# A change to a kernel

A Trainium2 kernel in Tile. Each change is traced through the code before it is run; then its result is given, and at the end why.

## The inputs

From the reference program:

~~~python
kernel_name = 'mk_gnn_ffn_d4_gnn_r16_cf23c2'
~~~

The reference program's inputs, by name, type and shape:

~~~text
x: float32 [625, 512]
src: int32 [10000]
dst: int32 [10000]
edge_weight: float32 [10000]
L0_gnn_W: float32 [512, 512]
L0_gnn_b: float32 [512]
L0_ffn_ln1_g: float32 [512]
L0_ffn_ln1_b: float32 [512]
L0_ffn_Wq: float32 [512, 512]
L0_ffn_bq: float32 [512]
L0_ffn_Wk: float32 [512, 512]
L0_ffn_bk: float32 [512]
L0_ffn_Wv: float32 [512, 512]
L0_ffn_bv: float32 [512]
L0_ffn_Wo: float32 [512, 512]
L0_ffn_bo: float32 [512]
L0_ffn_gate_W: float32 [512, 8]
L0_ffn_gate_b: float32 [8]
L0_ffn_W1: float32 [8, 512, 2048]
L0_ffn_b1: float32 [8, 2048]
L0_ffn_W2: float32 [8, 2048, 512]
L0_ffn_b2: float32 [8, 512]
L1_gnn_W: float32 [512, 512]
L1_gnn_b: float32 [512]
L1_ffn_ln_g: float32 [512]
L1_ffn_ln_b: float32 [512]
L1_ffn_wg_group: float32 [512, 4]
L1_ffn_wg_inner: float32 [4, 512, 8]
L1_ffn_W1: float32 [4, 8, 512, 128]
L1_ffn_b1: float32 [4, 8, 128]
L1_ffn_W2: float32 [4, 8, 128, 512]
L1_ffn_b2: float32 [4, 8, 512]
L1_ffn_gln_g: float32 [4, 512]
L1_ffn_gln_b: float32 [4, 512]
L2_gnn_gate_W: float32 [512, 4]
L2_gnn_gate_b: float32 [4]
L2_gnn_Wl: float32 [4, 2, 512, 512]
L2_gnn_bl: float32 [4, 2, 512]
L2_gnn_Wr: float32 [4, 2, 512, 512]
L2_ffn_W_ih: float32 [4, 2048, 512]
L2_ffn_W_hh: float32 [4, 2048, 512]
L2_ffn_b_ih: float32 [4, 2048]
L2_ffn_b_hh: float32 [4, 2048]
L2_ffn_W_sel: float32 [4, 1536]
L2_ffn_b_sel: float32 [4]
L3_gnn_W1: float32 [512, 1024]
L3_gnn_b1: float32 [1024]
L3_gnn_W2: float32 [1024, 512]
L3_gnn_b2: float32 [512]
L3_ffn_pos_w: float32 [512, 1, 3]
L3_ffn_pos_b: float32 [512]
L3_ffn_qkv_w: float32 [1536, 512]
L3_ffn_qkv_b: float32 [1536]
L3_ffn_wo_w: float32 [512, 512]
L3_ffn_wo_b: float32 [512]
~~~

## The kernel

This version passes the check below. Parts that the changes do not touch are left out, as marked.

~~~python
from contextlib import ExitStack
import concourse.bass as bass
import concourse.tile as tile
from concourse import mybir
from concourse.bass import ds
from concourse._compat import with_exitstack
F32 = mybir.dt.float32
F16 = mybir.dt.float16
F32R = mybir.dt.float32r
BF16 = mybir.dt.bfloat16
I32 = mybir.dt.int32
U32 = mybir.dt.uint32
# ... lines 13 to 17 left out
PSUM = bass.MemoryType.PSUM
# ... lines 19 to 24 left out
EC = EDGES // P
# ... lines 26 to 37 left out
GAP = 11
# ... lines 39 to 42 left out
class Ctx:
    def __init__(self, tc, ins, out, stack):
# ... lines 45 to 63 left out
        self.late = self.keep.tile([1, 1], I32, name="late_edges")
# ... lines 65 to 141 left out
    def feature_major(self, ps, dst, src, copy=None):
        nc = self.nc
        for t in range(NT):
# ... lines 145 to 148 left out
            to, of = dst[:, :, t * P:(t + 1) * P], pt[:, :KC * P].rearrange("p (k n) -> p k n", k=KC)
            copy(to, of) if copy else self.copy(t, to, of)
# ... lines 151 to 155 left out
    def top8(self, values, n, pool):
        nc = self.nc
        mx = pool.tile([P, n, 8], F32, name="top_v")
        at = pool.tile([P, n, 8], U32, name="top_i")
        for i in range(n):
            nc.vector.max(mx[:, i], values[:, i])
            nc.vector.max_index(at[:, i], mx[:, i], values[:, i])
        atf = pool.tile([P, n, 8], F32, name="top_f")
        nc.vector.tensor_copy(atf, at)
        return mx, atf
# ... lines 166 to 230 left out
    def attention(self, qT, kT, v, wo, scale, topk, finish):
# ... lines 232 to 234 left out
        with ExitStack() as st:
# ... lines 236 to 320 left out
            def project():
# ... lines 322 to 327 left out
                state["late"] = t, out
            n = len(turns)
            qk(0)
            for i in range(n + 3):
                late = state.pop("late", None)
# ... lines 333 to 343 left out
                if late:
                    finish(*late)
                if i + 1 < n:
                    qk(i + 1)
def graph_and_L0_gnn(C):
    nc, tc, I = C.nc, C.tc, C.ins
    W0, W1 = 512, N - 512
    with ExitStack() as st:
        E = st.enter_context
        pool = E(tc.tile_pool(name="g", bufs=1))
        T = lambda shape, name, dtype=F32: pool.tile(shape, dtype, name=name)
# ... lines 355 to 384 left out
        late = T([P, EC], "late")
        nc.vector.memset(late, 0.0)
        nc.gpsimd.memset(parts, 0.0)
        def sort(t):
# ... lines 389 to 398 left out
            def decode():
                nc.vector.scalar_tensor_tensor(late, left[0], 0.5, late, op0=ALU.is_ge, op1=ALU.add)
# ... lines 401 to 435 left out
        with ExitStack() as st2:
# ... lines 437 to 464 left out
            nlate, some = T([P, 1], "nlate"), C.late
            nc.vector.reduce_sum(nlate, late, axis=AX.X)
# ... lines 467 to 470 left out
        with tc.If(number > 0):
            with ExitStack() as st2:
# ... lines 473 to 476 left out
                nc.vector.scalar_tensor_tensor(source, ef[:, 0], 1.0, late, op0=ALU.add, op1=ALU.mult)
# ... lines 478 to 513 left out
        def targets(n0, w_):
            pr = ps.tile([128, 512], F32, name="pt")
            for s in range(NT):
                nc.tensor.matmul(pr[:P, :w_], C.ones[:P, :P], count[:, s, n0:n0 + w_],
                                 start=s == 0, stop=s == NT - 1)
            nc.scalar.copy(drow[:, n0:n0 + w_], pr[:P, :w_])
# ... lines 520 to 560 left out
def L0_exact(C, count, dcol, xn, w, bias):
    nc, tc = C.nc, C.tc
    with ExitStack() as st:
# ... lines 564 to 571 left out
        for t in range(NT):
            dg = C.small.tile([P, P], F32, name="junk")
            nc.vector.tensor_scalar(dg, C.ident[:P, :P], scol[:, t:t + 1], None, op0=ALU.mult)
            pr = ps.tile([128, 512], F32, name="pt")
            nc.tensor.matmul(pr[:P, :P], C.ones[:P, :P], dg, start=True, stop=True)
            nc.scalar.copy(srow[:, t * P:(t + 1) * P], pr[:P, :P])
# ... lines 578 to 587 left out
def L0_ffn(C):
    nc, tc, I = C.nc, C.tc, C.ins
# ... lines 590 to 593 left out
    with ExitStack() as st:
# ... lines 595 to 662 left out
        late = pool.tile([P, NT], F32, name="late")
        most = pool.tile([1, 1], I32, name="most")
        with ExitStack() as st2:
            E2 = st2.enter_context
            rpool = E2(tc.tile_pool(name="a_r", bufs=1))
            R = lambda shape, name: rpool.tile(shape, F32, name=name)
# ... lines 669 to 676 left out
            to = rpool.tile([P, NT], U32, name="to")
# ... lines 678 to 696 left out
            with tc.tile_pool(name="a_ps3", bufs=2, space=PSUM) as ps, tc.tile_pool(name="a_at", bufs=1) as work:
# ... lines 698 to 704 left out
                pr = pool.tile([P, NT, E8], F32, name="probs")
                nc.vector.tensor_tensor(pr, pg, gb[:P, None, :].to_broadcast([P, NT, E8]), ALU.add)
                mx = pool.tile([P, NT], F32, name="gmax")
                nc.vector.reduce_max(mx, pr, axis=AX.X)
                nc.vector.tensor_tensor(pr, pr, mx[:, :, None].to_broadcast([P, NT, E8]), ALU.subtract)
                nc.scalar.activation(pr, pr, AF.Exp)
                nc.vector.reduce_sum(mx, pr, axis=AX.X)
                nc.vector.reciprocal(mx, mx)
                nc.vector.tensor_tensor(pr, pr, mx[:, :, None].to_broadcast([P, NT, E8]), ALU.mult)
                tv, tf = C.top8(pr, NT, pool)
# ... lines 715 to 726 left out
                nc.vector.tensor_scalar(late, rk, float(SLOTS), None, op0=ALU.is_ge)
                nc.vector.scalar_tensor_tensor(slot, tf[:, :, 0], float(SLOTS), rk, op0=ALU.mult, op1=ALU.add)
                nc.vector.tensor_sub(beyond, beyond, slot)
                nc.vector.tensor_mul(beyond, beyond, late)
                nc.vector.tensor_add(slot, slot, beyond)
                nc.vector.tensor_copy(to, slot)
# ... lines 733 to 748 left out
                nc.vector.tensor_mul(mx, gv, late)
                nc.vector.tensor_tensor(sel, oh, mx[:, :, None].to_broadcast([P, NT, E8]), ALU.mult)
# ... lines 751 to 805 left out
            def take():
                for t in range(NT):
                    nc.gpsimd.indirect_dma_start(out=yt[:, t], out_offset=None, in_=made[:, :],
                                                 in_offset=bass.IndirectOffsetOnAxis(ap=to[:, t:t + 1], axis=0))
# ... lines 810 to 874 left out
    nc, tc, I = C.nc, C.tc, C.ins
# ... lines 876 to 900 left out
def L1_ffn(C):
    nc, tc, I = C.nc, C.tc, C.ins
    G, EX, NG = 4, 8, 5
    ALL, AT = G * EX, 10
    W = lambda name: I["L1_ffn_" + name]
    with ExitStack() as st:
        E = st.enter_context
        pool = E(tc.tile_pool(name="c", bufs=1))
        R = lambda shape, name: pool.tile(shape, F32, name=name)
# ... lines 910 to 939 left out
        lg = pool.tile([P, NT, NG, EX], F32, name="lg")
        nc.vector.memset(lg, FAR)
# ... lines 942 to 953 left out
        before = R([P, P], "before")
# ... lines 955 to 964 left out
        to = pool.tile([P, 4, NT], U32, name="to")
# ... lines 966 to 972 left out
        with tc.tile_pool(name="c_ps", bufs=2, space=PSUM) as ps, tc.tile_pool(name="c_x", bufs=1) as xpool:
# ... lines 974 to 979 left out
            for t in range(NT):
                pg = ps.tile([P, G], F32, name="pg", bufs=1)
                C.linear(pg, xT, t, wg)
                nc.vector.tensor_copy(lg[:, t, G, :G], pg)
                pi = ps.tile([P, G * EX], F32, name="pi", bufs=1)
                C.linear(pi, zT, t, wi.rearrange("p k g e -> p k (g e)"))
                nc.vector.tensor_copy(lg[:, t, :G].rearrange("p g e -> p (g e)"), pi)
            b1 = C.columns(pool, ps, W("b1").rearrange("g e h -> (g e) h"), ALL, "b1")
            n = NT * NG
            tv, tf = C.top8(lg.rearrange("p t g e -> p (t g) e"), n, pool)
# ... lines 990 to 1062 left out
            late, lj, slot = R([P, 4, NT], "late"), R([P, 2, NT], "lj"), R([P, 4, NT], "slot")
            nc.vector.tensor_scalar(late, rk, float(SLOTS), None, op0=ALU.is_ge)
            nc.vector.tensor_tensor(lj, late[:, :2], late[:, 2:], ALU.max)
# ... lines 1066 to 1071 left out
            nc.vector.tensor_mul(late[:, 2:], slot[:, 2:], lj)
            nc.vector.tensor_sub(slot[:, 2:], slot[:, 2:], late[:, 2:])
            nc.vector.tensor_copy(to, slot)
            nc.vector.tensor_tensor(score[:, :2], score[:, :2], lj, ALU.max)
            nc.vector.tensor_mul(late[:, 2:], score[:, 2:], lj)
            nc.vector.tensor_sub(score[:, 2:], score[:, 2:], late[:, 2:])
# ... lines 1078 to 1126 left out
        def take(j):
            rows[j] = [work.tile([P, NT, D], F32, name=f"r{i}", bufs=1) for i in range(2)]
            upto = DENSE + (ALL - EX * (1 - j)) * SLOTS
            for t in range(NT):
                for i in range(2):
                    nc.gpsimd.indirect_dma_start(out=rows[j][i][:, t], out_offset=None, in_=made[:upto, :],
                                                 in_offset=bass.IndirectOffsetOnAxis(ap=to[:, 2 * i + j, t:t + 1], axis=0))
# ... lines 1134 to 1172 left out
def L1_late(C, zT, tf, ss, b1, made):
    nc, tc = C.nc, C.tc
    G, EX = 4, 8
# ... lines 1176 to 1205 left out
def late_edges(C):
    return C.nc.values_load(C.late, min_val=0, max_val=EDGES, skip_runtime_bounds_check_because="a number of edges")
def L2_gnn(C):
    nc, tc, I = C.nc, C.tc, C.ins
    EX = 4
    W = lambda name: I["L2_gnn_" + name]
    icol = C.cols["icol"]
    with ExitStack() as st:
# ... lines 1214 to 1220 left out
        with tc.tile_pool(name="d_ps", bufs=2, space=PSUM) as ps, tc.tile_pool(name="d_parts", bufs=1) as first:
# ... lines 1222 to 1235 left out
            pr = pool.tile([P, NT, 8], F32, name="probs")
            nc.vector.memset(pr, -1.0)
            p4 = pool.tile([P, NT, EX], F32, name="p4")
            nc.vector.tensor_tensor(p4, pg, gb[:P, None, :].to_broadcast([P, NT, EX]), ALU.add)
        mx = pool.tile([P, NT], F32, name="gmax")
        nc.vector.reduce_max(mx, p4, axis=AX.X)
        nc.vector.tensor_tensor(p4, p4, mx[:, :, None].to_broadcast([P, NT, EX]), ALU.subtract)
        nc.scalar.activation(p4, p4, AF.Exp)
        nc.vector.reduce_sum(mx, p4, axis=AX.X)
        nc.vector.reciprocal(mx, mx)
        nc.vector.tensor_tensor(pr[:, :, :EX], p4, mx[:, :, None].to_broadcast([P, NT, EX]), ALU.mult)
        tv, tf = C.top8(pr, NT, pool)
# ... lines 1248 to 1256 left out
        for e in range(EX):
            wl, wr = (C.weight(W(n)[e, 0].rearrange("(k p) n -> p k n", p=128), KC) for n in ("Wl", "Wr"))
            hT = work.tile([128, KC, N], F32, name="hT")
            for c in range(KC):
# ... lines 1261 to 1266 left out
                if e == 0 and c == 1:
                    late = late_edges(C)
                    with tc.If(late > 0):
# ... lines 1270 to 1329 left out
def L2_ffn(C):
    nc, tc, I = C.nc, C.tc, C.ins
    S = 4
# ... lines 1333 to 1339 left out
    with ExitStack() as st:
# ... lines 1341 to 1351 left out
        def split(raw, e, g, s):
            if g == 3:
                to = lambda i: aside[:, 3 * e + s - 1, i]
            else:
                to = lambda i: wp[e][:, s, i, :, g]
            part = lambda i: to(i).rearrange("p j (u r) -> p u j r", r=32)
            left = raw.rearrange("p (u j r) -> p u j r", u=4, j=4)
            if g == 2:
                nc.vector.tensor_scalar_mul(raw, raw, 2.0)
            nc.scalar.copy(part(0), left)
            nc.vector.tensor_tensor(left, left, part(0), ALU.subtract)
            nc.scalar.copy(part(1), left)
            nc.vector.tensor_tensor(part(2), left, part(1), ALU.subtract)
# ... lines 1365 to 1369 left out
        with ExitStack() as st2:
# ... lines 1371 to 1462 left out
            def share(e, i, n0, n):
# ... lines 1464 to 1468 left out
                to = drive[at, n0 + 1:n0 + 1 + n]
                nc.vector.tensor_tensor(to, pg[at, :n], to, ALU.add)
# ... lines 1471 to 1492 left out
            for e in range(S):
                for r, g in enumerate(TURNS):
# ... lines 1495 to 1510 left out
                    for n0, n in HALVES if whole else ((0, BEFORE),):
                        gt = pgt.tile([128, HALVES[0][1], 4], F32, name="gt")
                        for s in range(4):
# ... lines 1514 to 1525 left out
                            if pieces and (s % 2 or (whole and s)):
                                split(*pieces.pop(0))
                            if s == 2 or (not whole and s != 1 and e == S - 1):
                                turned()
                        if g == 0:
                            waiting.append((lambda a=(g, gt, n0, n): driven(*a),))
                        elif whole:
                            waiting.append((lambda a=(g, gt, n0, n): driven(*a), lambda a=(e, 1, n0, n): share(*a),
                                            lambda a=(n0, n): bent(*a), lambda a=(e, 0, n0, n): share(*a))
                                           + ((lambda a=n0: bases(a),) if e == S - 1 else ()))
                        nc.sync.dma_start(gx[e, g, :, n0 * 4:(n0 + n) * 4], gt[:, :n].rearrange("p n c -> p (n c)"))
                        if not n0:
                            nc.gpsimd.tensor_copy(begun[0][:, e * 4 + g], gt[:, :STEPS])
                    assert not pieces
                    for a, _, s in made_o:
                        nc.sync.dma_start(parts_o[a][:, 3 * s - 3:3 * s], aside[:, 3 * a + s - 1])
                    if taken == len(halves) and not o0:
                        st4.close()
                        last = E(tc.tile_pool(name="e_wo", bufs=1, side="right"))
                        for a in range(S):
                            o0.append(last.tile([128, D], F32, name=f"o0{a}"))
                            load_whh(o0[a].rearrange("p (k n) -> p k n", k=1), a, 3, 0, 1)
            while waiting:
                turned()
            load(4 * S + 3)
            outer = C.outer
        hist = E(tc.tile_pool(name="e_hist2", bufs=1, side="right")).tile([128, HELD, KC], F32, name="hist")
        begin = C.dram.tile([128, 2 * P + 1, KC], F32, name="hist_begin")
        state = st1.enter_context(tc.tile_pool(name="e_state", bufs=1))
        with tc.tile_pool(name="e_ps3", bufs=1, space=PSUM) as ps:
            recurrence(C, state, ps, wp, (o0, ob, parts_o), wsel, gx, xl, xv, (hist, begin), xTd, W("WihT"), bias, ORDER, begun)
        st1.close()
        C.open_mid("left")
        nc.sync.dma_start(C.x[:, NT - 1], x4d)
        kept.append(C.x[:, NT - 1])
        with tc.tile_pool(name="e_ps4", bufs=3, space=PSUM) as ps, tc.tile_pool(name="e_begin", bufs=1) as of:
            first = of.tile([128, 2 * P + 1, KC], F32, name="hist_first")
            nc.sync.dma_start(first, begin)
            for t in (2, 3, 4, 0, 1):
                pt = ps.tile([P, D], F32, name="pt")
                at, n0 = (first, t * P + 1) if t < 2 else (hist, (t * P + 1) % HELD)
                for s in range(KC):
                    nc.tensor.transpose(pt[:, s * 128:(s + 1) * 128], at[:, n0:n0 + P, s], C.ident)
                if t < NT - 1:
                    nc.scalar.copy(C.x[:, t], kept[t])
                    kept[t] = C.x[:, t]
                nc.vector.tensor_add(C.x[:, t], kept[t], pt)
                C.seen(t, fresh=t == 2)
    outer.close()
def recurrence(C, pool, ps, wp, wo, wsel, gx, xl, xv, hists, xTd, wih, bias, order, begun):
    nc, tc = C.nc, C.tc
    S = 4
    hist, begin = hists
    o0, ob, parts_o = wo
    t_ = lambda shape, name, dtype=F32: pool.tile(shape, dtype, name=name)
    gxb = [begun[0]] + [t_([128, S * 4, STEPS, 4], f"gxb{i}") for i in range(1, DEEP)]
    xlb = [begun[1]] + [t_([1, S, STEPS + 1], f"xlb{i}") for i in range(1, DEEP)]
    xvb = [begun[2]] + [t_([S, S, STEPS + 1], f"xvb{i}") for i in range(1, DEEP)]
    xrow = t_([1, 8], "xrow")
    gl, gm, gi = t_([S, 8], "gl"), t_([S, 8], "gm"), t_([S, 8], "gi", U32)
    left = t_([128, KC, 4 * GAP + 1], "left")
    hT, r1, r2 = (left[:, :, k * GAP] for k in (2, 3, 4))
    upper = left.bitcast(BF16)[:, :, 1::2]
    wide = slice(2 * GAP, 4 * GAP + 1)
    col = t_([128, 16, 3 * GAP + 1], "col")
    ga, go = t_([128, 12], "ga"), t_([128, 4], "go")
    seq, cs, so = t_([128, 3, 8], "seq"), t_([128, 8], "cs"), t_([128, 4], "so")
    cell_c = cs[:, 1::2]
    th = t_([128, 4], "th")
    mx, ix = t_([S, 8], "mx"), t_([S, 8], "ix", U32)
    pa = ps.tile([128, 256], F32, name="pa")
    pbl = ps.tile([128, 256], F32, name="pb")
    pb, lg = pbl[:, :128], pbl[0:S, 128:136]
    po = ps.tile([128, 128], F32, name="po")
    acc = ps.tile([128, 512], F32, name="acc")
    later = acc[:, :BEHIND]
    wslot, xslot = t_([128, 128], "wslot"), t_([128, BEHIND], "xslot")
    stage = t_([128, BEHIND, 4], "stage")
    nc.vector.memset(left, 0.0)
    nc.vector.memset(seq, 0.0)
    for t in (pa, pbl, po, acc):
        nc.vector.memset(t, 0.0)
    nc.vector.memset(xrow, FAR)
    nc.vector.memset(gl, FAR)
# ... lines 1610 to 1617 stand in the diff
    late, early = range(nums[0], nums[len(late)]), range(nums[len(late)], nums[-1] + 1)
    for k in ("cl", "go", "ga0", "ce"):
        sem[k] = nc.alloc_semaphore(f"lstm_{k}")
    loaded = [nc.alloc_semaphore(f"lstm_dma{i}") for i in range(DEEP)]
    slot, used, out, kept, whole, put_by = (nc.alloc_semaphore(f"lstm_{k}") for k in ("slot", "used", "out", "kept", "whole", "put_by"))
    free = [[nc.alloc_semaphore(f"lstm_free_{k}{i}") for k in ("dve", "act")] for i in range(DEEP)]
    def fetch(b):
        at = b % DEEP
        yield nc.sync.dma_start(gxb[at].rearrange("p a u c -> p a (u c)"),
                                gx[:, :, :, b * STEPS * 4:(b + 1) * STEPS * 4].rearrange("s q p f -> p (s q) f"))
        yield nc.sync.dma_start(xvb[at], xv[:, :, b * STEPS:(b + 1) * STEPS + 1])
        yield nc.sync.dma_start(xlb[at], xl[:, b * STEPS:(b + 1) * STEPS + 1].rearrange("(o i) n -> o i n", o=1))
    def there(engine, b):
        if b:
            engine.wait_ge(loaded[b % DEEP], 48 * (b // DEEP + (b % DEEP > 0)))
    nc.scalar.activation(th[0:1, 0:1], C.ones[0:1, 0:1], AF.Tanh)
    with tc.tile_critical():
        with nc.Block() as block:
            @block.sync
            def _(sync):
                def block_of(b):
                    if b >= DEEP:
                        for f in free[b % DEEP]:
                            sync.wait_ge(f, b // DEEP)
                    if b * STEPS >= BEFORE:
                        sync.wait_ge(kept, 32 * 8 * ((b * STEPS - BEFORE) // BEHIND + 1))
                    for d in fetch(b):
                        d.then_inc(loaded[b % DEEP], 16)
                        yield
                def bring(j):
                    c, e, g, s, k = LATER[j]
                    q = order[g]
                    nc.sync.dma_start(wslot, wih[e, k * 128:(k + 1) * 128, q * 512 + s * 128:q * 512 + (s + 1) * 128]).then_inc(slot, 16)
                    n0 = BEFORE + c * BEHIND
                    nc.sync.dma_start(xslot, xTd[k, :, n0:n0 + BEHIND]).then_inc(slot, 16)
                def put(j):
                    c, e, g, s, k = LATER[j]
                    n0 = BEFORE + c * BEHIND
                    for p in (0, 64):
                        nc.sync.dma_start(gx[e, g, p:p + 64, n0 * 4:(n0 + BEHIND) * 4],
                                          stage[p:p + 64].rearrange("p n c -> p (n c)")).then_inc(kept, 16)
                        yield
                for e in range(S):
                    nc.sync.dma_start(lo[e], parts_o[e][:, 8 if e else 0:]).then_inc(whole, 16)
                bring(0)
                sync.sem_inc(slot)
                after = list(block_of(1)) and list(block_of(2)) and []
                for n in range(N - 1):
                    sync.wait_ge(used, n + 1)
                    if n + 1 < len(LATER):
                        bring(n + 1)
                    b, u = divmod(n, STEPS)
                    if u == 1 and 0 < b < BLOCKS - 2:
                        after.append(block_of(b + 2))
                    if n == PUT_BY:
                        nc.sync.dma_start(begin, hist[:, :2 * P + 1]).then_inc(put_by, 16)
                    if after and next(after[0], True):
                        after.pop(0)
                    if n % 4 == 3 and n < len(LATER):
                        sync.wait_ge(out, (n + 1) // 2)
                    if n % 16 == 15 and n < len(LATER):
                        after.insert(0, put(n))
                    sync.sem_inc(slot, 1 if n + 1 < len(LATER) else 33)
            @block.gpsimd
            def _(pool):
                with pool.Fori(0, N):
                    pool.wait_ge(sem["lg"], 1)
                    pool.sem_clear(late)
                    for k in ("go", "ga0", "cl"):
                        pool.sem_inc(sem[k])
                    pool.wait_ge(sem["ga"], 1)
# ... lines 1689 to 1695 stand in the diff
                body = lambda k: nc.body(name(k), valid_engines=[ET.PE])
                cell = pe.alloc_register("lstm_cell")
                guess = pe.alloc_register("lstm_guess")
                def logits():
                    pe.wait_ge(sem["c"], 1)
                    for s in range(KC):
                        pe.matmul(lg, cs[:, 2 * s + 1:2 * s + 2].to_broadcast([128, S]), wsel[:, 1, s], start=s == 0, stop=False)
                    pe.wait_ge(sem["x"], 1)
                    pe.matmul(lg, ones, xrow, start=False, stop=False)
                    pe.wait_ge(sem["h"], 1)
                    for s in range(KC):
                        m = pe.matmul(lg, hT[:, s:s + 1].to_broadcast([128, S]), wsel[:, 0, s], start=False, stop=s == KC - 1)
                    m.then_inc(sem["lg"])
                def gates(e, out, gs, k):
                    s, i = divmod(k, 3)
                    for j in range(4):
                        m = pe.matmul(out[32 * j:32 * j + 2 * GAP + 1], upper[:, s, wide],
                                      wp[e][:, s, i, j, gs[0]:gs[1]].rearrange("p g n -> p (g n)"), start=k == 0, stop=k == 11,
                                      skip_group_check=True)
                        yield m
                def opened(e, ss):
                    for s in ss:
                        for i in range(3 if s else 1):
                            for j in range(4):
                                to = po[32 * j:32 * j + 2 * GAP + 1]
                                if s:
                                    m = pe.matmul(to, upper[:, s, wide], of(e, 3 * s - 3 + i)[:, j], start=False,
                                                  stop=s == 3 and i == 2, skip_group_check=True)
                                else:
                                    m = pe.matmul(to.rearrange("p (u r) -> p u r", r=32), left[:, 0, :2 * GAP + 1],
                                                  o0[e].rearrange("p (u j r) -> p j u r", u=4, j=4)[:, j],
                                                  start=True, stop=False, skip_group_check=True)
                    return m
                def tree(reg, k, to):
                    pe.br_lt(reg, 2, on_true=name(k + "01"), on_false=name(k + "23"))
                    with body(k + "01"):
                        pe.br_lt(reg, 1, on_true=name(to(0)), on_false=name(to(1)))
                    yield
                    with body(k + "23"):
                        pe.br_lt(reg, 3, on_true=name(to(2)), on_false=name(to(3)))
                    yield
                def guessed(e):
                    with body(f"guess{e}"):
                        logits()
                        pe.br(name(f"first{e}"))
                    with body(f"first{e}"):
                        opened(e, (0,))
                        pe.wait_ge(sem["hb"], 1)
                        for k in range(10):
                            list(gates(e, pa, (0, 2), k))
                        pe.wait_ge(sem["ix"], 1)
                        pe.reg_load(cell, ix[0:1, 0:1])
                        pe.br_eq(cell, e, on_true=name(f"rest{e}"), on_false=name("missed"))
                    with body(f"rest{e}"):
                        pe.wait_ge(sem["cl"], 1).then_inc(sem["cl"], -1)
                        for k in (10, 11):
                            ms = list(gates(e, pa, (0, 2), k))
                        ms[-1].then_inc(sem["a"])
                        for k in range(12):
                            ms = list(gates(e, pb, (2, 3), k))
                            if k == 5:
                                pe.wait_ge(sem["g"], 1)
                                pe.reg_load(guess, gi[e:e + 1, 0:1])
                        ms[-1].then_inc(sem["b"])
                        pe.wait_ge(whole, 16 * S)
                        opened(e, (1,))
                        pe.sem_inc(slot, -33)
                        opened(e, (2, 3)).then_inc(sem["o"])
                        pe.wait_ge(slot, 33)
                        pe.matmul(later, wslot, xslot, start=False, stop=True, skip_group_check=True).then_inc(used)
                        pe.br(name("next"))
                pe.wait_ge(sem["g"], 1)
                pe.reg_load(guess, gi[0:1, 0:1])
                pe.sem_inc(slot, 33)
                with pe.Fori(0, N):
                    for half in enumerate(tree(guess, "guess", lambda e: f"guess{e}")):
                        for e in (2 * half[0], 2 * half[0] + 1):
                            guessed(e)
                    with body("missed"):
                        again = tree(cell, "again", lambda e: f"first{e}")
                        next(again)
                    next(again)
                    nc.switch_bb(name("next"))
            @block.scalar
            def _(act):
                for n in range(N):
                    b, u = divmod(n, STEPS)
                    if not u:
                        there(act, b)
                    act.wait_ge(sem["ga0"], 1).then_inc(sem["ga0"], -1)
                    act.copy(xrow[:, :S], xlb[b % DEEP][:, :, u + 1]).then_inc(sem["x"])
                    if n == HELD:
                        act.wait_ge(put_by, 16)
                    m = act.copy(hist[:, n % HELD], hT)
                    if u == STEPS - 1 and b < BLOCKS - DEEP:
                        m.then_inc(free[b % DEEP][1])
                    act.wait_ge(sem["ga"], 1)
                    act.activation(seq[:, 0:2, 1::2], ga[:, :8].rearrange("p (g s) -> p g s", g=2), AF.Sigmoid).then_inc(sem["if"])
                    act.wait_ge(sem["ga"], 2)
                    act.activation(seq[:, 2, 0::2], ga[:, 8:], AF.Tanh, scale=0.5).then_inc(sem["ifg"])
                    act.wait_ge(sem["c"], 1)
                    act.activation(th, cell_c, AF.Tanh).then_inc(sem["th"])
                    act.wait_ge(sem["ao"], 1)
                    act.activation(so, go, AF.Sigmoid).then_inc(sem["so"])
                    if n < len(LATER) and n % 4 == 3:
                        c, e, g, s, k = LATER[n]
                        if n >= 16 and s == 0:
                            act.wait_ge(kept, 32 * (n // 16))
                        act.wait_ge(used, n + 1)
                        q = (e * 4 + order[g]) * 4 + s
                        act.activation(stage[:, :, s], later, AF.Identity, bias=bias[:, q:q + 1]).then_inc(out)
                        act.wait_ge(out, 2 * (n // 4) + 1)
                        act.activation(later, C.ones[:, 0:1].to_broadcast([128, BEHIND]), AF.Copy, scale=0.0).then_inc(out)
            @block.vector
            def _(dve):
                wait = lambda k, n=1: dve.wait_ge(sem[k], n)
                dve.memset(gi.bitcast(F32), 0.0).then_inc(sem["g"])
                dve.tensor_copy(xrow[:, :S], xlb[0][:, :, 0]).then_inc(sem["x"])
                dve.memset(cs, 0.0).then_inc(sem["c"])
                dve.memset(th, 0.0).then_inc(sem["th"])
                wait("th")
                dve.memset(so, 0.0).then_inc(sem["so"])
                def head(b, u):
                    gxs = gxb[b % DEEP].rearrange("p (e g) u c -> p e g u c", e=S)
                    wait("so")
                    dve.tensor_tensor(hT, th, so, ALU.mult).then_inc(sem["h"])
                    wait("h")
                    dve.tensor_tensor(r1, hT, upper[:, :, 2 * GAP], ALU.subtract).then_inc(sem["r"])
                    wait("r")
# ... lines 1825 to 1834 stand in the diff
                    wait("gm")
                    dve.max_index(gi, gm, gl).then_inc(sem["g"])
                    wait("ix")
# ... lines 1838 to 1859 stand in the diff
                for b in range(BLOCKS):
                    there(dve, b)
                    if not b:
                        head(0, 0)
                    with dve.Fori(int(not b), STEPS) as u:
                        tail()
                        head(b, u)
                    if b < BLOCKS - DEEP:
                        dve.sem_inc(free[b % DEEP][0])
                tail()
                wait("so")
                dve.tensor_tensor(hist[:, N % HELD], th, so, ALU.mult)
        nc.gpsimd.drain()
        for k in list(sem.values()) + loaded + sum(free, []) + [slot, used, out, kept, whole, put_by]:
            nc.gpsimd.sem_clear(k)
def L3_gnn(C):
    nc, tc, I = C.nc, C.tc, C.ins
    W = lambda name: I["L3_gnn_" + name]
    K2 = 8
    with ExitStack() as st:
        E = st.enter_context
        pool = E(tc.tile_pool(name="f", bufs=1))
        ps = E(tc.tile_pool(name="f_ps", bufs=2, space=PSUM))
        count = C.load_graph(pool, "count")
        trow = C.graph_row(pool, "trow")
        m = pool.tile([P, NT, N], F32R, name="m_whole")
        gain = pool.tile([P, NT], F32, name="gain")
        nc.vector.tensor_copy(gain, C.cols["tcol"])
        for t in range(NT):
            C.whole(m[:, t], count[:, t], t, True)
        xn = pool.tile([P, NT, D], F32, name="xn")
        C.normed(xn)
        part = lambda n, j: (W(n)[:, j * 512:(j + 1) * 512] if n == "W1" else W(n)[j * 512:(j + 1) * 512, :]
                             ).rearrange("(k p) n -> p k n", p=128)
        w1 = [C.weight(part("W1", j), KC, xn[0:1, NT - 1, 0:1]) for j in range(2)]
        w2 = [C.weight(part("W2", 0), KC, xn[0:1, NT - 1, 0:1])]
        aT = pool.tile([128, KC, N], F32, name="aT")
        parts = [pool.tile([P, NT, D], F32R, name=f"xn_{k}") for k in ("hi", "lo")]
        for t in range(NT):
            C.halves(parts[0][:, t], parts[1][:, t], xn[:, t], C.cols["tcol"][:, t:t + 1])
        C.aggregate_T(ps, aT, m, parts, trow)
        b1 = C.columns(pool, ps, W("b1").rearrange("(c p) -> c p", p=128), K2, "b1")
        b2 = C.row_bcast(pool, W("b2"), D, "b2")
        hT = pool.tile([128, K2, N], F32, name="hT")
        for j in range(2):
            for c in range(4):
                for n0, w in HALVES:
                    ph = ps.tile([128, 512], F32, name="pa")
                    C.linear_T(ph[:, :w], aT, n0, w, w1[j], c)
                    nc.scalar.activation(hT[:, j * 4 + c, n0:n0 + w], ph[:, :w], AF.Relu,
                                         bias=b1[:, j * 4 + c:j * 4 + c + 1])
            if j == 0:
                late = late_edges(C)
                with tc.If(late > 0):
                    L3_exact(C, part, xn, count, trow, b1, b2, ps)
                    nc.vector.memset(gain, 0.0)
                    nc.vector.memset(b2, 0.0)
        w2.append(C.weight(part("W2", 1), KC))
        hw = [pool.tile([P, NT, D], F32R, name=f"hw_{k}") for k in ("hi", "lo")]
        for t in range(NT):
            po = ps.tile([P, D], F32, name="po")
            C.linear(po, hT[:, 0:4], t, w2[0], stop=False)
            C.linear(po, hT[:, 4:8], t, w2[1], start=False)
            C.halves(hw[0][:, t], hw[1][:, t], po, C.cols["tcol"][:, t:t + 1])
        for t in range(NT):
            po = ps.tile([P, D], F32, name="po")
            for i in range(2):
                C.aggregate(po, m, t, hw[i], start=not i, stop=i == 1)
            y = pool.tile([P, D], F32, name="y", bufs=2)
            nc.vector.scalar_tensor_tensor(y, po, gain[:, t:t + 1], b2[:P], op0=ALU.mult, op1=ALU.add)
            nc.vector.scalar_tensor_tensor(C.x[:, t], y, 0.0, C.x[:, t], op0=ALU.max, op1=ALU.add)
            C.seen(t)
def L3_exact(C, part, xn, count, trow, b1, b2, ps):
    nc, tc = C.nc, C.tc
    tcol = C.cols["tcol"]
    with tc.tile_pool(name="fx", bufs=1) as pool:
        tsq = pool.tile([P, NT], F32, name="fx_tsq")
        nc.vector.tensor_mul(tsq, tcol, tcol)
        for t in range(NT):
            C.symmetric(count, t, count, tsq, tcol, trow[:P])
# ... lines 1940 to 1967 left out
    nc, tc, I = C.nc, C.tc, C.ins
# ... lines 1969 to 2057 left out
~~~

## The check

Each version is built for the chip and then run in the instruction-level simulator with its race detector on. The run must end, and the outputs must be finite and agree with the reference within bounds. A version can fail by a data race, a semaphore race, a deadlock, NaN or inf, wrong values, a read of memory that it has not written, or a refusal by the build. The simulator fills memory that was never written with NaN and refuses most reads of bytes that still belong to an earlier tile. Tile gives a tile its slot at its first write; tiles of one tag take their slots in the order in which the code first writes them, while other ready work may be reordered; a deadlock over slots is found when the kernel is built.

## Change 1, to the kernel above

~~~diff
--- before.py
+++ after.py
@@ -1610,8 +1610,8 @@
     ones = C.ones[0:1, 0:S]
     lo = [t_([128, 9 if not e else 1, 4, 128], f"o_rest{e}", BF16) for e in range(S)]
     of = lambda e, q: lo[0][:, q] if not e else ob[e][:, q] if q < 8 else lo[e][:, 0]
-    late = "g x a ta b tb ga if ifg o to ao pr c so th".split()
-    early = "lg mx ix gl gm gs h r hb".split()
+    late = "g x a ta b tb ga if ifg o to ao c so th".split()
+    early = "lg mx ix gl gm h r hb".split()
     sem = {k: nc.alloc_semaphore(f"lstm_{k}") for k in late + early}
     nums = [getattr(v, "num", v) for v in sem.values()]
     assert nums == list(range(nums[0], nums[0] + len(nums))), nums
@@ -1689,7 +1689,7 @@
                     pool.sem_clear(early)
                     pool.sem_inc(sem["ce"])
                     pool.wait_ge(sem["if"], 1)
-                    pool.tensor_tensor(seq[:, 2, 1::2], seq[:, 1, 1::2], cell_c, ALU.mult).then_inc(sem["pr"])
+                    pool.tensor_tensor(seq[:, 2, 1::2], seq[:, 1, 1::2], cell_c, ALU.mult).then_inc(sem["ifg"])
             @block.tensor
             def _(pe):
                 name = lambda k: f"lstm_pe_{k}"
@@ -1825,10 +1825,10 @@
                     dve.tensor_tensor(r2, r1, upper[:, :, 3 * GAP], ALU.subtract).then_inc(sem["hb"])
                     wait("lg")
                     dve.max(mx, lg).then_inc(sem["mx"])
+                    wait("mx")
+                    dve.max_index(ix, mx, lg).then_inc(sem["ix"])
                     dve.scalar_tensor_tensor(gl[:, :S], lg[:, :S], KEPT, xvb[b % DEEP][:, :, ds(u + 1, 1)].rearrange("p i u -> p (i u)"),
                                              op0=ALU.mult, op1=ALU.add).then_inc(sem["gl"])
-                    wait("mx")
-                    dve.max_index(ix, mx, lg).then_inc(sem["ix"])
                     wait("gl")
                     dve.max(gm, gl).then_inc(sem["gm"])
                     wait("go").then_inc(sem["go"], -1)
@@ -1838,22 +1838,20 @@
                     cell = nc.values_load(ix[0:1, 0:1], engines=(ET.DVE,), min_val=0, max_val=S - 1,
                                           skip_runtime_bounds_check_because="the argmax of four")
                     dve.tensor_copy(col[:, :, 3 * GAP], gxs[:, ds(cell, 1), :, ds(u, 1), :].rearrange("p a g u c -> p (a g) (u c)")
-                                    ).then_inc(sem["gs"])
+                                    ).then_inc(sem["ta"])
                 def tail():
-                    wait("gs")
                     wait("a")
                     dve.transpose(col[:, :8, :32], pa.rearrange("p (b r) -> p b r", r=32)).then_inc(sem["ta"])
-                    wait("ta")
+                    wait("ta", 2)
                     dve.reduce_sum(ga[:, :8], col[:, :8, ::GAP], axis=AX.X).then_inc(sem["ga"])
+                    wait("ce").then_inc(sem["ce"], -1)
                     wait("b")
                     dve.transpose(col[:, 8:12, :32], pb.rearrange("p (b r) -> p b r", r=32)).then_inc(sem["tb"])
                     wait("tb")
                     dve.reduce_sum(ga[:, 8:], col[:, 8:12, ::GAP], axis=AX.X).then_inc(sem["ga"])
-                    wait("ce").then_inc(sem["ce"], -1)
                     wait("o")
                     dve.transpose(col[:, 12:, :32], po.rearrange("p (s r) -> p s r", r=32)).then_inc(sem["to"])
-                    wait("pr")
-                    wait("ifg")
+                    wait("ifg", 2)
                     dve.tensor_tensor_scan(cs, seq[:, 0], seq[:, 2], 0.0, op0=ALU.mult, op1=ALU.add).then_inc(sem["c"])
                     wait("to")
                     dve.reduce_sum(go, col[:, 12:, ::GAP], axis=AX.X).then_inc(sem["ao"])
~~~

### Trace

1. The hunks, in order.
- Hunk 1: `late` loses "pr", `early` loses "gs". `late` has 14 names and `early` has 9. It touches allocation and the two cleared ranges.
- Hunk 2: the Pool product into `seq[:, 2, 1::2]` increments "ifg" instead of "pr".
- Hunk 3: `wait("mx")` and `dve.max_index(ix, mx, lg)` move ahead of the `scalar_tensor_tensor` into `gl`. It touches `mx`, `ix`, `lg` (PSUM tile `pbl`), "mx", "ix", "gl".
- Hunk 4: the copy into `col[:, :, 3 * GAP]` increments "ta" instead of "gs"; `wait("gs")` goes; `wait("ta")` becomes 2; the "ce" wait moves ahead of `wait("b")`; `wait("pr")` and `wait("ifg")` become `wait("ifg", 2)`.

2. Allocation. The ranges are built from `nums[len(late)]`, evaluated before `late` is rebound, so they cover 14 and 9 semaphores. In the printed lines, `sem["pr"]` and `sem["gs"]` occur only on removed lines. The final clear walks `sem.values()`. No name dangles.

3. The Pool cycle per step n: wait lg ≥ 1, clear `late`, raise go, ga0, cl, wait ga ≥ 1, clear `early`, raise ce, wait if ≥ 1, product. "ta" sits in `late`; "gs" sat in `early`. Is the new "ta" increment of the copy ordered after the clear of `late`? In `head`, `wait("go").then_inc(sem["go"], -1)` stands before the copy, and Pool raises go only after `pool.sem_clear(late)`. The "g" increment of the passing code hangs behind the same wait, one instruction earlier. The copy's increment cannot be wiped.

4. Values of "ta". Step 0: starts 0, clear gives 0, copy in `head(0, 0)` gives 1, transpose in `tail` gives 2, `wait("ta", 2)` passes. Step 1: the clear needs lg(1), which needs `pe.wait_ge(sem["h"], 1)`, raised in `head(1)`, issued after the `wait("ta", 2)` of `tail(0)`; h was cleared with `early` in step 0. So the clear follows the wait. A middle step repeats 2, 0, 1, 2. Last step N-1: `head` gives 1, the final `tail()` gives 2. Could stale 2 satisfy the wait? The DVE passed go of the same step, so the clear is behind it. Only both increments reach 2; the value 1 has no waiter.

5. Dropping `wait("gs")` leaves the copy and the first transpose back to back with only `wait("a")` between. Do they share bytes? `col` is [128, 16, 34], as 3·11+1 = 34. The copy writes column 33; the transpose writes columns 0 to 31. Disjoint. The first reader, `reduce_sum(ga[:, :8], col[:, :8, ::GAP])`, reads columns 0, 11, 22, 33. The Trainium skill, "VectorE: DVE Perf Modes", states that a same-engine read after write needs a semaphore. `wait("ta", 2)` supplies it for both writers. The later reductions over `col[:, 8:12]` and `col[:, 12:]` also read column 33 and are issued behind that wait.

6. The release of `gxb`: `dve.sem_inc(free[b % DEEP][0])` follows the last `head` of a block directly, before and after the change. The removed `wait("gs")` stood in the next `tail`, after that increment, so it never guarded it. Nothing is lost here.

7. Was "gs" needed to order the copy before the clear of `early`? Its name is gone, so no increment meets that clear. The other `early` increments (lg, mx, ix, gl, gm, h, r, hb) are each waited on by the DVE or PE before ga(n) can rise: hb and ix by the PE before "a", the rest in `head`.

8. Values of "ifg". Step 0: clear 0; ACT's Tanh into `seq[:, 2, 0::2]` after ga ≥ 2 gives one; Pool's product after if ≥ 1 gives one, in either order; total 2. The scan reads `seq[:, 0]` and `seq[:, 2]`. The sigmoid that writes `seq[:, 0:2, 1::2]` precedes "if", which precedes the product, so it is covered through Pool's increment. Both increments follow ga(n), hence go(n), hence the clear. The next clear needs lg(n+1), after h(n+1), after the DVE's `wait("ifg", 2)`. The product reads `cell_c`; the scan overwrites `cs` only after the product's completion increment. Two engines raise one semaphore, but the sole waiter asks for the full count, so one pair of increments alone meets it. The same holds for step N-1.

9. Hunk 3. `max_index(ix, mx, lg)` still follows `wait("mx")`. The write of `gl` now comes after it; `wait("gl")` still precedes `dve.max(gm, gl)`. Both read `lg` on one engine.

10. Can the earlier "ix" free the PE to write `pbl` while the `gl` instruction still reads `lg`? After `pe.wait_ge(sem["ix"], 1)` the PE waits cl, runs `gates(e, pa, (0, 2), k)` for k = 10, 11, raises "a", then writes `pb = pbl[:, :128]`. `pbl` is 256 fp32, 1 KiB, one bank; `lg` is partitions 0 to 3, columns 128 to 135; the matmul with j = 0 writes partitions 0 to 22. Same bank, same quadrant.

11. What ordered them before? In the passing code the `gl` instruction was issued before `max_index`, and "ix" rose on completion of the later one; the DVE queue is strict FIFO per the Trainium skill, "PSUM — Partial Sum Buffer". Now "ix" rises before the `gl` instruction completes. Waits on the PE before its first `pb` write: ix, then cl. Pool raises cl after lg alone. `pe.wait_ge(sem["g"], 1)`, which does follow gl through gm, comes only at `k == 5`, after six rounds, 24 matmuls into `pb`. So k = 0 to 5 writes into the bank have no order with the DVE read of `lg`.

12. The bytes are disjoint: columns 0 to 127 against 128 to 131. The same page states that a TensorE write and a VectorE read on one bank and quadrant collide even at disjoint columns, returning wrong data. The k = 0 matmul has `start=True`, which clears bits but no data, so `lg` values themselves survive. The margin in time is eight `pa` matmuls against one small DVE instruction; no semaphore holds it. The gap exists at step 0 and at every step through N-1.

13. The moved "ce" wait. ce comes from Pool after ga ≥ 1, raised by the reduction just above the wait; no cycle forms. It still precedes every `early` increment of `head(n+1)`. ce runs 0, 1, 0 each step.

14. Weighing. The merged counters "ta" and "ifg" close in steps 3 to 8, with no deadlock or ambiguous wait. One fault remains: the unordered DVE read of `lg` against the PE writes of `pb` in one PSUM bank and quadrant, present from step 0. The uncertainty is whether the detector flags disjoint columns of one bank; the check lists bank conflicts among data races. The forecast is a failure by that conflict.

Verdict before the run: it fails with a data race (chance of passing: 35 in 100).

### Result

The version failed with a data race.

~~~text
PsumBankConflict: PSUM bank conflict (core 0): PE WRITE(pb_19048) and the earlier DVE READ(pb_19048) both use PSUM bank 5, partitions 0-31, and nothing orders them: the earlier instruction is DVE instruction #1756 and engine PE is only synchronized with DVE instructions through #1755.
Prior Instruction I-30058 : DVE TensorScalarPtr out=[dt.float32@gl_19034_set:[[8, 4], [1, 4]]] in=[dt.float32@pb_19048_set+128:[[256, 4], [1, 4]], 0.45, dt.float32@xvb0_17716_set+1:[[24, 4], [6, 4]]] op0=AluOpType.mult reverse0=False op1=AluOpType.add reverse1=False apply_transpose=False is_tensor_scalar_addr=False is_scalar_tensor_tensor=True is_tensor_tensor_scan=False negate_second_output=False  update:S[lstm_gl]++1
Current Instruction I-22051 :  PE Matmult out=[dt.float32@pb_19048_set:[[256, 23], [1, 128]]] in=[dt.bfloat16@wp0_17710_set+256:[[18432, 128], [1, 128]], dt.bfloat16@left_19037_set+45:[[360, 128], [2, 23]]] start_tensor_calc=True stop_tensor_calc=False tile_size=(128, 32) tile_position=(0, 0) 
~~~

## Trying a fix

Steps 10 to 12 found this fault. DVE #1756 is the `scalar_tensor_tensor` that reads `pb_19048` at +128, the `lg` columns, and raises `lstm_gl`; PE, synchronized only through #1755, the moved `max_index`, writes the same tile at `k == 0` in PSUM bank 5, partitions 0-31.

~~~diff
--- before.py
+++ after.py
@@ -1748,4 +1748,5 @@
                         pe.br_eq(cell, e, on_true=name(f"rest{e}"), on_false=name("missed"))
                     with body(f"rest{e}"):
+                        pe.wait_ge(sem["gl"], 1)
                         pe.wait_ge(sem["cl"], 1).then_inc(sem["cl"], -1)
                         for k in (10, 11):
~~~

The PE now waits for "gl" before any write to `pb`, while the early "ix" still lets it resolve the branch. The risk is Pool's clear of `early`: it needs ga, which needs "a", and "a" is raised only after this wait, so the count cannot vanish first. A stale count is excluded by the wait on "c" in `logits`, which follows "ce". Computing `gl` needs nothing from this PE body. A hidden fault in the merged counters remains possible but unlikely. Chance of passing: 88 in 100.

The patched version passed the check.

The run confirms that the wait on "gl" orders the read before the `pb` writes, with the early "ix" kept; it did not test the merged counters or the "ce" move alone, and nothing was run on a chip. The patch cures the fault. It gives up the overlap of the `gl` read with the eight `pa` matmuls of k = 10 and 11. A wait just before the last of them would do too, since "a", and so the clear of `early`, would still come after it (not run).

## Why change 1 failed

The rule is stated by the Trainium skill, "PSUM — Partial Sum Buffer": a TensorE write and a VectorE read on one bank and quadrant collide even at disjoint columns. Before the change the `gl` read stood ahead of `max_index` in the strict FIFO of the VectorE queue, so "ix" covered both.

On a chip an overlap would raise `PSUM_COLLISION` and could corrupt `gl`. Only timing, eight `pa` matmuls among it, separates the pair (not run).

The trace in hindsight. Steps 10 to 12 decided it and named the pair that the message reports.

Step 1 is false: "`late` has 14 names and `early` has 9". The new lists hold 15 and 8. Step 2 repeats it with "cover 14 and 9 semaphores"; the ranges cover 15 and 8. The ranges come from `len(late)`, so the miscount changes nothing.

Step 14 says that "the check lists bank conflicts among data races"; the printed check does not name bank conflicts, and only the result shows one counted as a data race. The result settles the doubt of step 14: the detector flags disjoint columns of one bank and quadrant. The patched version keeps `wait("ta", 2)`, `wait("ifg", 2)` and the moved "ce" wait, which agrees with steps 3 to 8 and 13 in the simulator only.

To carry over. When VectorE compute instructions are reordered around one that raises a semaphore the PE waits on, check that every read or write of a PSUM bank and quadrant the PE then writes still precedes that signal, or give the PE a wait on that access's own signal or on that of a later VectorE compute instruction, even where the columns are disjoint.
